# A change to a kernel

A Trainium2 kernel in raw Bass. Each change is traced through the code before it is run; then its result is given, and at the end why.

## The inputs

From the reference program:

~~~python
kernel_name = 'mk_adj_seq_d2_adj_r2_86c053'
~~~

The reference program's inputs, by name, type and shape:

~~~text
x: float32 [4096, 128]
adj: int32 [4096, 4096]
L0_gnn_w_qkv: float32 [128, 384]
L0_gnn_w_proj: float32 [128, 128]
L0_gnn_b_proj: float32 [128]
L0_gnn_w1: float32 [128, 512]
L0_gnn_b1: float32 [512]
L0_gnn_w2: float32 [512, 128]
L0_gnn_b2: float32 [128]
L0_gnn_g1: float32 [128]
L0_gnn_be1: float32 [128]
L0_gnn_g2: float32 [128]
L0_gnn_be2: float32 [128]
L1_gnn_w_qkv: float32 [128, 384]
L1_gnn_w_proj: float32 [128, 128]
L1_gnn_b_proj: float32 [128]
L1_gnn_w1: float32 [128, 512]
L1_gnn_b1: float32 [512]
L1_gnn_w2: float32 [512, 128]
L1_gnn_b2: float32 [128]
L1_gnn_g1: float32 [128]
L1_gnn_be1: float32 [128]
L1_gnn_g2: float32 [128]
L1_gnn_be2: float32 [128]
~~~

## The kernel

This version passes the check below. Parts that the changes do not touch are left out, as marked.

~~~python
from contextlib import ExitStack
import concourse.bass as bass
from concourse import mybir
ALU = mybir.AluOpType
ACT = mybir.ActivationFunctionType
AXIS = mybir.AxisListType
F32 = mybir.dt.float32
F32R = mybir.dt.float32r
BF16 = mybir.dt.bfloat16
I32 = mybir.dt.int32
U32 = mybir.dt.uint32
P = 128
N = 4096
HEADS, HD = 8, 16
PAIRS = HEADS // 2
FF = 512
LAYERS = 2
EPS = 1e-5
SCALE = HD ** -0.5
MASKED = -(2.0 ** 100)
FAR = 69.0
LOWEST = -3e38
TILE = 512
NB = N // TILE
NS = TILE // P
MT = N // P
CHUNK = 512
NC = N // CHUNK
KROWS = 3 * HD
BROWS = KROWS + 2
VW = HD + 1
A_BANKS = 3
P_SLOTS = 4
Q_SLOTS = 3
M_SLOTS = 6
N_SLOTS = 8
ADJ_SLOTS = 4
LAG = 2
LEAD = 16
PASSES = NB * 2
UNITS = NS * NC * 4
JOBS, JOB_AT = [], {}
def _turn(p):
    for pair in (p % 2 * 2, p % 2 * 2 + 1):
        JOB_AT["turn", p // 2, pair] = len(JOBS)
        JOBS.append(("turn", p, 0, 0, pair))
for _p in range(PASSES):
    for _u in range(UNITS):
        if _p > 0 and _u == 4:
            _turn(_p - 1)
        _q, _mb, _j = _u // (4 * NC), _u // 4 % NC, _u % 4
        JOB_AT["score", _p, _q, _mb, _j] = len(JOBS)
        JOBS.append(("score", _p, _q, _mb, _j))
_turn(PASSES - 1)
NJ = len(JOBS)
FIRST_JOBS = UNITS + 2 + LEAD
STEPS = PASSES * MT
def jobs_before(t):
    p, r = t // MT, t % MT
    return min(FIRST_JOBS + p * (UNITS + 2) + 4 * r + min(r, 2), NJ)
def step_of_job(j):
    return (j - FIRST_JOBS) * MT / (UNITS + 2)
def visit_jobs(v):
    p, q, mb = v // (NS * NC), v // NC % NS, v % NC
    return JOB_AT["score", p, q, mb, 0], JOB_AT["score", p, q, mb, 3]
C_QK, C_V, C_PROJ, C_W1, C_W2 = 0, 1024, 1152, 1280, 1792
C_BP, C_B2, C_G1, C_BE1, C_G2, C_BE2, C_B1 = 2304, 2432, 2560, 2561, 2562, 2563, 2564
WCOLS = 2568
S_Q, S_K, S_ONES = 0, 1, 2
def gnn_kernel(nc, x, adj, adj_t, weights, signs, ident, ident_f, out):
    ctx = ExitStack()
    with ctx:
        def sb(name, shape, dt):
            return ctx.enter_context(nc.sbuf_tensor(name, shape, dt))
        def sem(name):
            return ctx.enter_context(nc.semaphore(name))
        q_dram = nc.dram_tensor("q_dram", (NB, P, PAIRS, TILE), F32, kind="Internal").ap()
        m01_dram = nc.dram_tensor("m01_dram", (NB * MT, P, TILE), I32, kind="Internal").ap()
        mn_dram = nc.dram_tensor("mn_dram", (NB * NS * NC, P, CHUNK), BF16, kind="Internal").ap()
        mt_dram = nc.dram_tensor("mt_dram", (NB * MT, P, TILE), BF16, kind="Internal").ap()
        o_dram = nc.dram_tensor("attn_dram", (NB, P, 2, TILE), F32, kind="Internal").ap()
        idb = sb("idb", [P, P], BF16)
        idf = sb("idf", [P, P], F32)
# ... lines 84 to 88 left out
        q_t = sb("q_t", [P, Q_SLOTS, PAIRS, TILE], F32R)
        v_sb = sb("v_sb", [P, MT * HEADS * VW + 16], F32)
        v_rows = v_sb[:, 0:MT * HEADS * VW].rearrange("p (t h d) -> p t h d", t=MT, d=VW)
        adj_in = sb("adj_in", [P, ADJ_SLOTS, CHUNK], I32)
        mask01 = sb("mask01", [P, M_SLOTS, TILE], I32)
        mask_n = sb("mask_n", [P, N_SLOTS, CHUNK], BF16)
        spill = sb("spill", [P, A_BANKS, TILE], BF16)
        pmax = sb("pmax", [P, 2, NS * 4, NC], F32)
        neg = sb("neg", [P, NS * 4], F32)
        neg_hi = sb("neg_hi", [P, NS * 4], F32)
        stage = sb("stage", [P, NS * 2, P], F32)
        o_sb = sb("o_sb", [P, 2, TILE], F32)
        arena = sb("arena", [P, P_SLOTS * 4 * TILE + MT * TILE // 2], F32)
        p_buf = arena[:, 0:P_SLOTS * 4 * TILE].rearrange("p (s j c) -> p s j c", s=P_SLOTS, j=4)
        mask_t = arena[:, P_SLOTS * 4 * TILE:].bitcast(BF16).rearrange("p (s c) -> p s c", s=MT)
        at = [0]
        def carve(cols):
            a = arena[:, at[0]:at[0] + cols]
            at[0] += cols
            return a
# ... lines 109 to 127 left out
        PS = ctx.enter_context(nc.psum_tensor("PS", [P, 8, TILE], F32))
        ps_b, ps_o, ps_a = PS[:, 0:4, :], PS[:, 4, :], PS[:, 5:8, :]
        loaded, w_here, x_copied, set_up, phase_end = (
            sem("loaded"), sem("w_here"), sem("x_copied"), sem("set_up"), sem("phase_end"))
# ... lines 132 to 136 left out
        q_stored = [sem("q_stored_0"), sem("q_stored_1")]
        q_loaded = [sem(f"q_loaded_{i}") for i in range(Q_SLOTS)]
        adj_loaded = [sem(f"adj_loaded_{i}") for i in range(ADJ_SLOTS)]
        mn_stored = [sem(f"mn_stored_{i}") for i in range(N_SLOTS)]
        mn_loaded = [sem(f"mn_loaded_{i}") for i in range(N_SLOTS)]
        adjt_loaded = [sem(f"adjt_loaded_{i}") for i in range(M_SLOTS)]
        n_made, mask01_made, t_made, p_masked = sem("n_made"), sem("mask01_made"), sem("t_made"), sem("p_masked")
        m01_stored, mt_stored = [sem(f"m01_stored_{i}") for i in range(M_SLOTS)], sem("mt_stored")
        mt_loaded = [sem(f"mt_loaded_{i}") for i in range(4)]
        a_scored, a_done, neg_ready = sem("a_scored"), sem("a_done"), sem("neg_ready")
        half_added = sem("half_added")
        b_scored, b_exped, pv_done, o_kept = sem("b_scored"), sem("b_exped"), sem("pv_done"), sem("o_kept")
        o_stored = [sem("o_stored_0"), sem("o_stored_1")]
        o_loaded, o_turned, attn_ready = sem("o_loaded"), sem("o_turned"), sem("attn_ready")
        attn_turned, attn_kept, proj_ready = sem("attn_turned"), sem("attn_kept"), sem("proj_ready")
        hid_ready, gelu_done, ff_ready, x3_ready, out_stored = (
            sem("hid_ready"), sem("gelu_done"), sem("ff_ready"), sem("x3_ready"), sem("out_stored"))
        def phase_barrier(eng, n):
            eng.drain().then_inc(phase_end, 1)
            eng.wait_ge(phase_end, 5 * n)
        NV = PASSES * NS * NC
        def visit_step(v):
            return step_of_job(visit_jobs(v)[0])
        def tile_of(v):
            return v // (2 * NS * NC) * NS * NC + v % (NS * NC)
        def rows_made(L, v):
            return L == 0 and v // (NS * NC) % 2 == 0
        ROWS_MADE = [sum(rows_made(0, u) for u in range(v)) for v in range(NV + 1)]
        def rows_loads(L, v):
            before = sum(not rows_made(l, u) for l in range(L) for u in range(v % N_SLOTS, NV, N_SLOTS))
            return before + sum(not rows_made(L, u) for u in range(v % N_SLOTS, v + 1, N_SLOTS))
        def rows_stores(v):
            return sum(rows_made(0, u) for u in range(v % N_SLOTS, v + 1, N_SLOTS))
        def pooled(L, t):
            return L > 0 or t // MT % 2 == 1 or t % 2 == 1
        def made(L, t):
            return L == 0 and t // MT % 2 == 0
        POOLED = [[sum(pooled(L, u) for u in range(t)) for t in range(STEPS + 1)] for L in range(LAYERS)]
        MADE = [sum(made(0, u) for u in range(t)) for t in range(STEPS + 1)]
        def masked_before(L, t):
            return sum(POOLED[l][STEPS] for l in range(L)) + POOLED[L][t]
        def fills(L, t):
            return sum(len(range(t % M_SLOTS, STEPS, M_SLOTS)) for _ in range(L)) + t // M_SLOTS + 1
        def stores(t):
            return sum(made(0, u) for u in range(t % M_SLOTS, t + 1, M_SLOTS))
        NTT = NB * MT
        block = ctx.enter_context(nc.Block())
        @block.sync
        def _(sp):
            sp.dma_start(out.rearrange("(a b) c -> a (b c)", a=P), x.rearrange("(a b) c -> a (b c)", a=P)).then_inc(x_copied, 16)
            def x_rows(g):
                return out[g * TILE:(g + 1) * TILE, :].rearrange("(t p) c -> p t c", p=P)
            def load_adj(v):
                m, i = ROWS_MADE[v], tile_of(v)
                if m >= ADJ_SLOTS:
                    sp.wait_ge(n_made, m - ADJ_SLOTS + 1)
                sp.dma_start(adj_in[:, m % ADJ_SLOTS, :],
                             adj[i // NC * P:(i // NC + 1) * P, i % NC * CHUNK:(i % NC + 1) * CHUNK]
                             ).then_inc(adj_loaded[m % ADJ_SLOTS], 16)
            def store_rows(v):
                slot = v % N_SLOTS
                sp.wait_ge(n_made, ROWS_MADE[v + 1])
                sp.dma_start(mn_dram[tile_of(v)], mask_n[:, slot, :]).then_inc(mn_stored[slot], 16)
            def load_rows(L, v):
                slot, u = v % N_SLOTS, v - N_SLOTS
                if u >= 0:
                    sp.wait_ge(a_done, L * NJ + visit_jobs(u)[1] + 1)
                    if rows_made(L, u):
                        sp.wait_ge(mn_stored[slot], rows_stores(u) * 16)
                if L == 0:
                    u = v - NS * NC
                    sp.wait_ge(mn_stored[u % N_SLOTS], rows_stores(u) * 16)
                sp.dma_start(mask_n[:, slot, :], mn_dram[tile_of(v)]).then_inc(mn_loaded[slot], 16)
            def load_t(L, t):
                nb, s, slot = t // (2 * MT), t % MT, t % M_SLOTS
                if t >= M_SLOTS:
# ... lines 213 to 223 left out
            def store_masks(t):
                nb, s, slot = t // (2 * MT), t % MT, t % M_SLOTS
                sp.wait_ge(mask01_made, MADE[t + 1])
                sp.dma_start(m01_dram[nb * MT + s], mask01[:, slot, :]).then_inc(m01_stored[slot], 16)
                sp.wait_ge(t_made, MADE[t + 1])
                sp.dma_start(mt_dram[nb * MT + s], mask_t[:, s, :]).then_inc(mt_stored, 16)
            def load_added(L, i):
                nb, s = i // MT, i % MT
                if i >= 4:
                    sp.wait_ge(mt_loaded[i % 4], i // 4 * 16)
                if nb > 0:
                    sp.wait_ge(b_scored, L * 2 * STEPS + 2 * ((nb - 1) * 2 * MT + MT + s) + 2)
                sp.dma_start(mask_t[:, s, :], mt_dram[i]).then_inc(mt_loaded[i % 4], 16)
            def load_q(L, nb):
                if nb >= Q_SLOTS:
                    sp.wait_ge(b_scored, L * 2 * STEPS + (nb - Q_SLOTS + 1) * 4 * MT)
                slot = (L * NB + nb) % Q_SLOTS
                sp.dma_start(q_t[:, slot].rearrange("p i c -> p (i c)").bitcast(F32),
                             q_dram[nb].rearrange("p i c -> p (i c)")).then_inc(q_loaded[slot], 16)
            def store_o(L, i):
                gi = L * 2 * NB + i
                sp.wait_ge(o_kept, gi + 1)
                sp.dma_start(o_dram[i // 2, :, i % 2, :], o_sb[:, gi % 2, :]).then_inc(o_stored[gi % 2], 16)
            for L in range(LAYERS):
# ... lines 248 to 265 left out
                order = [(visit_step(v) - N_SLOTS + 1.6, "r", v) for v in range(NV) if not rows_made(L, v)]
                order += [(visit_step(v) - 6.5, "a", v) for v in range(NV) if rows_made(L, v)]
                order += [(visit_step(v) - 1.8, "w", v) for v in range(NV) if rows_made(L, v)]
                order += [(t - M_SLOTS + 2.2, "t", t) for t in range(STEPS)]
                if L == 0:
                    order += [(t - 1, "s", t) for t in range(STEPS) if made(L, t)]
                else:
                    order += [(i // MT * 2 * MT + i % MT - 8, "m", i) for i in range(NTT)]
                for nb in range(NB):
                    order.append((step_of_job(JOB_AT["score", 2 * nb, 0, 0, 0]) - 12, "q", nb))
                for i in range(2 * NB):
                    order.append(((i + 1) * MT + 4, "o", i))
                for _, kind, i in sorted(order):
                    if kind == "r":
                        load_rows(L, i)
                    if kind == "a":
                        load_adj(i)
                    if kind == "w":
                        store_rows(i)
# ... lines 285 to 296 left out
                if L == 0:
                    for slot in range(N_SLOTS):
                        sp.wait_ge(mn_stored[slot], sum(rows_made(0, v) for v in range(slot, NV, N_SLOTS)) * 16)
                    sp.wait_ge(mt_stored, NTT * 16)
                    for slot in range(M_SLOTS):
                        sp.wait_ge(m01_stored[slot], sum(made(0, u) for u in range(slot, STEPS, M_SLOTS)) * 16)
                phase_barrier(sp, 3 * L + 2)
                for g in range(NB + 1):
# ... lines 305 to 319 left out
        def _(pe):
            pe.wait_ge(set_up, 2)
            added = [0]
            def turn_normed(gx):
                pe.wait_ge(xn_ready, gx + 1)
                if gx >= 2:
                    pe.wait_ge(xn_kept, gx - 1)
                for t in range(NS):
                    mm = pe.transpose(PS[:, gx % 2, t * P:(t + 1) * P], xn[:, gx % 2, t, :], idf[:])
                mm.then_inc(xn_turned, 1)
            def project_group(gi, gx):
                pe.wait_ge(xn_kept, gx + 1)
                for i in range(2 * PAIRS):
                    k = gi * 2 * PAIRS + i
                    if k >= 4:
                        pe.wait_ge(qk_kept, k - 3)
                    pe.matmul(PS[:, 2 + i % 4, :], wts[:, C_QK + i * P:C_QK + (i + 1) * P], xn_t[:, gx % 2, :],
                              start=True, stop=True).then_inc(qk_ready, 1)
                if gi >= 2:
                    pe.wait_ge(v_kept, gi - 1)
                for t in range(NS):
                    mm = pe.matmul(PS[:, 6 + gi % 2, t * P:(t + 1) * P], xn_t[:, gx % 2, t * P:(t + 1) * P],
                                   wts[:, C_V:C_PROJ], start=True, stop=True)
                mm.then_inc(v_ready, 1)
            def project(L):
                turn_normed(2 * L * NB)
                for g in range(NB):
                    gi, gx = L * NB + g, 2 * L * NB + g
                    if g + 1 < NB:
                        turn_normed(gx + 1)
                    project_group(gi, gx)
            def a_job(L, j):
                kind, p, q, mb, i = JOBS[j]
                base, gb = L * NJ, L * NB + p // 2
                bank = ps_a[:, j % A_BANKS, :]
                if j >= A_BANKS:
                    pe.wait_ge(a_done, base + j - A_BANKS + 1)
                if kind == "score":
                    if p % 2 == 0 and q == 0 and mb == 0 and i == 0:
                        pe.wait_ge(q_loaded[gb % Q_SLOTS], (gb // Q_SLOTS + 1) * 16)
                    pair, r0 = p % 2 * 2 + i // 2, 64 * (i % 2)
                    pe.matmul(bank, q_t[r0:r0 + KROWS, gb % Q_SLOTS, pair, q * P:(q + 1) * P],
                              k_t[r0:r0 + KROWS, pair, mb * TILE:(mb + 1) * TILE], start=True, stop=True).then_inc(a_scored, 1)
                else:
                    if i % 2 == 0:
                        pe.wait_ge(neg_ready, L * PASSES + p + 1)
                    for t in range(NS):
                        mm = pe.transpose(bank[:, t * P:(t + 1) * P], stage[:, t * 2 + i % 2, :], idf[:])
                    mm.then_inc(a_scored, 1)
            def gather_v(L, t):
                quad, s = t // MT % 2, t % MT
                pe.wait_ge(b_exped, L * 2 * STEPS + 2 * t + 2)
                if pooled(L, t):
                    pe.wait_ge(p_masked, masked_before(L, t + 1))
                if s == 0:
                    done = L * 2 * NB + t // MT
                    if done > 0:
                        pe.wait_ge(o_kept, done)
                for j in range(4):
                    h = 4 * quad + j
                    mm = pe.matmul(ps_o[32 * j:32 * j + 32, :], v_sb[:, (s * HEADS + h) * VW:(s * HEADS + h) * VW + 32],
                                   p_buf[:, t % P_SLOTS, j, :], start=s == 0, stop=s == MT - 1, skip_group_check=True)
                mm.then_inc(pv_done, 1)
            def score_b(L, t, j):
                nb, quad, s = t // (2 * MT), t // MT % 2, t % MT
                r0, pair = 64 * (j % 2), 2 * quad + j // 2
                return pe.matmul(ps_b[:, j, :], k_t[r0:r0 + BROWS, pair, s * P:(s + 1) * P],
                                 q_t[r0:r0 + BROWS, (L * NB + nb) % Q_SLOTS, pair, :],
                                 start=True, stop=j >= 2 and pooled(L, t))
            def add_mask(s, j, part):
                r0 = 64 * part
                return pe.matmul(ps_b[:, j, :], idb[r0:r0 + 64, :], mask_t[r0:r0 + 64, s, :],
                                 start=False, stop=part != j % 2)
            def b_step(L, t):
                nb, quad, s = t // (2 * MT), t // MT % 2, t % MT
                jobs = range(jobs_before(t), jobs_before(t + 1))
                for j in jobs[:2]:
                    a_job(L, j)
                if L == 0:
                    pe.wait_ge(t_made, nb * MT + s + 1)
                else:
                    pe.wait_ge(mt_loaded[s % 4], (nb * MT + s) // 4 * 16 + 16)
                if t > 0:
                    pe.wait_ge(b_exped, L * 2 * STEPS + 2 * t - 1)
                if s == 0:
                    pe.wait_ge(a_done, L * NJ + JOB_AT["turn", nb, 2 * quad + 1] + 1)
                score_b(L, t, 0), score_b(L, t, 1)
                if len(jobs) >= 4:
                    add_mask(s, 0, 0), add_mask(s, 1, 1).then_inc(half_added, 1)
                    added[0] += 1
                    if t > 0:
                        pe.wait_ge(b_exped, L * 2 * STEPS + 2 * t)
                    score_b(L, t, 2), score_b(L, t, 3)
                    pe.wait_ge(half_added, added[0])
                    if pooled(L, t):
                        add_mask(s, 1, 0), add_mask(s, 0, 1).then_inc(b_scored, 2)
                        for j in jobs[2:]:
                            a_job(L, j)
                    else:
                        add_mask(s, 1, 0), add_mask(s, 0, 1).then_inc(b_scored, 1)
                        add_mask(s, 2, 0), add_mask(s, 3, 1).then_inc(half_added, 1)
                        added[0] += 1
                        for j in jobs[2:]:
                            a_job(L, j)
                        pe.wait_ge(half_added, added[0])
                        add_mask(s, 3, 0), add_mask(s, 2, 1).then_inc(b_scored, 1)
                else:
                    for j in range(2):
                        mm = pe.matmul(ps_b[:, j, :], idb[:], mask_t[:, s, :], start=False, stop=True)
                    mm.then_inc(b_scored, 1)
                    for j in jobs[2:]:
                        a_job(L, j)
                    if t > 0:
                        pe.wait_ge(b_exped, L * 2 * STEPS + 2 * t)
                    score_b(L, t, 2)
                    mm = score_b(L, t, 3)
                    if not pooled(L, t):
                        for j in range(2, 4):
                            mm = pe.matmul(ps_b[:, j, :], idb[:], mask_t[:, s, :], start=False, stop=True)
                    mm.then_inc(b_scored, 1)
                if t >= LAG:
                    gather_v(L, t - LAG)
            def attend(L):
                for j in range(FIRST_JOBS):
                    a_job(L, j)
                for t in range(STEPS):
                    b_step(L, t)
                for t in range(STEPS - LAG, STEPS):
                    gather_v(L, t)
            def turn_o(gi):
                pe.wait_ge(o_loaded, (gi + 1) * 16)
                if gi > 0:
                    pe.wait_ge(attn_kept, gi)
                    pe.wait_ge(x3_ready, gi - 1 if gi > 1 else 0)
                for t in range(NS):
                    for half in range(2):
                        i = 2 * t + half
                        mm = pe.transpose(PS[:, 1 + i // 4, (i % 4) * P:(i % 4 + 1) * P],
                                          o_in[:, half, t * P:(t + 1) * P], idf[:])
                mm.then_inc(o_turned, 1)
            def turn_attn(gi):
                pe.wait_ge(attn_ready, gi + 1)
                for t in range(NS):
                    mm = pe.transpose(PS[:, 1, t * P:(t + 1) * P], attn[:, t * P:(t + 1) * P], idf[:])
                mm.then_inc(attn_turned, 1)
            def project_attn(gi):
                pe.wait_ge(attn_kept, gi + 1)
                for t in range(NS):
                    mm = pe.matmul(PS[:, 2, t * P:(t + 1) * P], attn_t[:, t * P:(t + 1) * P],
                                   wts[:, C_PROJ:C_W1], start=True, stop=True)
                mm.then_inc(proj_ready, 1)
            def turn_normed_2(gx):
                pe.wait_ge(xn_ready, gx + 1)
                pe.wait_ge(xn_kept, gx)
                for t in range(NS):
                    mm = pe.transpose(PS[:, 0, t * P:(t + 1) * P], xn[:, gx % 2, t, :], idf[:])
                mm.then_inc(xn_turned, 1)
            def hidden(gi, gx, f):
                if f == 0:
                    pe.wait_ge(xn_kept, gx + 1)
                if gi > 0:
                    pe.wait_ge(gelu_done, gi * 4 - 3 + f)
                pe.matmul(PS[:, 4 + f, :], wts[:, C_W1 + f * P:C_W1 + (f + 1) * P], xn_t[:, gx % 2, :],
                          start=True, stop=True).then_inc(hid_ready, 1)
            def second_layer(gi):
                pe.wait_ge(gelu_done, gi * 4 + 4)
                if gi > 0:
                    pe.wait_ge(x3_ready, gi)
                for t in range(NS):
                    for f in range(4):
                        mm = pe.matmul(PS[:, 3, t * P:(t + 1) * P], g_t[:, f, t * P:(t + 1) * P],
                                       wts[:, C_W2 + f * P:C_W2 + (f + 1) * P], start=f == 0, stop=f == 3)
                mm.then_inc(ff_ready, 1)
            def feed_forward(L):
                turn_o(L * NB)
# ... lines 495 to 518 left out
        def _(act):
            act.dma_start(idb[:], ident).then_inc(loaded, 16)
            act.dma_start(idf[:], ident_f).then_inc(loaded, 16)
            act.dma_start(sgn[:], signs).then_inc(loaded, 16)
            act.wait_ge(loaded, 48)
            act.drain().then_inc(set_up, 1)
            def keep_normed(gx, bank, scale_col, bias_col):
                act.wait_ge(xn_turned, gx + 1)
                nc.scalar.activation(xn_t[:, gx % 2, :], PS[:, bank, :], ACT.Identity, bias=wts[:, bias_col:bias_col + 1],
                                     scale=wts[:, scale_col:scale_col + 1]).then_inc(xn_kept, 1)
            def round_qk(gi):
                for i in range(2 * PAIRS):
                    k = gi * 2 * PAIRS + i
                    act.wait_ge(qk_ready, k + 1)
                    if k >= 4:
                        act.wait_ge(qk_kept, k - 3)
                    dst = t1[:, i % 4, :].bitcast(F32R)
                    if i < PAIRS:
                        nc.scalar.activation(dst, PS[:, 2 + i % 4, :], ACT.Copy).then_inc(t1_ready, 1)
                    else:
                        nc.scalar.activation(dst, PS[:, 2 + i % 4, :], ACT.Identity, bias=sgn[:, S_ONES:S_ONES + 1],
                                             scale=1.0).then_inc(t1_ready, 1)
            def keep_v(gi, g):
                act.wait_ge(v_ready, gi + 1)
                nc.scalar.activation(
                    v_rows[:, g * NS:(g + 1) * NS, :, 0:HD],
                    PS[:, 6 + gi % 2, :].rearrange("p (t h d) -> p t h d", t=NS, d=HD), ACT.Copy).then_inc(v_kept, 1)
            def project(L):
                keep_normed(2 * L * NB, 0, C_G1, C_BE1)
                for g in range(NB):
                    gi, gx = L * NB + g, 2 * L * NB + g
                    if g + 1 < NB:
                        if g >= 1:
                            act.wait_ge(v_ready, gi)
                        keep_normed(gx + 1, (gx + 1) % 2, C_G1, C_BE1)
                    round_qk(gi)
                    keep_v(gi, g)
            def exp_pair(L, t, half):
                k = L * 2 * STEPS + 2 * t + half
                act.wait_ge(b_scored, k + 1)
                if half == 0 and t >= P_SLOTS:
                    act.wait_ge(pv_done, L * STEPS + t - P_SLOTS + 1)
                nc.scalar.activation(p_buf[:, t % P_SLOTS, 2 * half:2 * half + 2, :], ps_b[:, 2 * half:2 * half + 2, :],
                                     ACT.Exp, scale=SCALE).then_inc(b_exped, 1)
            def keep_o(L, i):
                gi = L * 2 * NB + i
                act.wait_ge(pv_done, L * STEPS + (i + 1) * MT)
                if gi >= 2:
                    act.wait_ge(o_stored[gi % 2], gi // 2 * 16)
                nc.scalar.copy(o_sb[:, gi % 2, :], ps_o[:, :]).then_inc(o_kept, 1)
            def mask_rows(v):
                m, slot, u = ROWS_MADE[v], v % N_SLOTS, v - N_SLOTS
                act.wait_ge(adj_loaded[m % ADJ_SLOTS], (m // ADJ_SLOTS + 1) * 16)
                if u >= 0:
                    act.wait_ge(a_done, visit_jobs(u)[1] + 1)
                    if rows_made(0, u):
                        act.wait_ge(mn_stored[slot], rows_stores(u) * 16)
                nc.scalar.activation(mask_n[:, slot, :], adj_in[:, m % ADJ_SLOTS, :].bitcast(U32), ACT.Exp,
                                     bias=far[:], scale=MASKED).then_inc(n_made, 1)
            def attend(L):
                visits = [v for v in range(NV) if rows_made(L, v)]
                made = 0
                while made < len(visits) and visit_step(visits[made]) < 3:
                    mask_rows(visits[made])
                    made += 1
                for t in range(STEPS):
                    exp_pair(L, t, 0)
                    if t > LAG and t % MT == LAG:
                        keep_o(L, t // MT - 1)
                    exp_pair(L, t, 1)
                    while made < len(visits) and visit_step(visits[made]) - 3 < t + 1:
                        mask_rows(visits[made])
                        made += 1
                keep_o(L, 2 * NB - 1)
            def keep_attn(gi):
                act.wait_ge(attn_turned, gi + 1)
                if gi > 0:
                    act.wait_ge(proj_ready, gi)
                nc.scalar.copy(attn_t, PS[:, 1, :]).then_inc(attn_kept, 1)
            def gelu(gi, f):
                if f == 0 and gi > 0:
                    act.wait_ge(ff_ready, gi)
                act.wait_ge(hid_ready, gi * 4 + f + 1)
                nc.scalar.activation(g_t[:, f, :], PS[:, 4 + f, :], ACT.Gelu_apprx_tanh,
                                     bias=wts[:, C_B1 + f:C_B1 + f + 1]).then_inc(gelu_done, 1)
            def feed_forward(L):
                keep_attn(L * NB)
                for g in range(NB):
                    gi, gx = L * NB + g, (2 * L + 1) * NB + g
                    keep_normed(gx, 0, C_G2, C_BE2)
                    for f in range(3):
                        gelu(gi, f)
                    if g + 1 < NB:
                        keep_attn(gi + 1)
                    gelu(gi, 3)
            for L in range(LAYERS):
                act.wait_ge(w_here, 16 * (L + 1))
                project(L)
                phase_barrier(act, 3 * L + 1)
                attend(L)
                phase_barrier(act, 3 * L + 2)
                feed_forward(L)
                phase_barrier(act, 3 * L + 3)
        @block.vector
        def _(dve):
            dve.memset(minus_half[:], -0.5)
            dve.memset(stage[:], 0.0)
            dve.memset(far[:], FAR)
            dve.memset(v_sb[:], 0.0)
            dve.drain()
            dve.memset(v_rows[:, :, :, HD:VW], 1.0)
            dve.drain().then_inc(set_up, 1)
            def norm_stats(src, gx):
                for t in range(NS):
                    dve.bn_stats(stats[:, t, :], src[:, t, :])
                dve.drain()
                for t in range(NS):
                    last = dve.bn_aggr(mv[:, gx % 2, t, :], stats[:, t, :])
                last.then_inc(var_ready, 1)
                dve.drain()
            def norm_rows(src, gx):
                dve.wait_ge(rstd_ready, gx + 1)
                if gx >= 2:
                    dve.wait_ge(xn_turned, gx - 1)
                for t in range(NS):
                    last = dve.tensor_scalar(xn[:, gx % 2, t, :], src[:, t, :], mv[:, gx % 2, t, 0:1],
                                             rstd[:, gx % 2, t:t + 1], ALU.subtract, ALU.mult)
                last.then_inc(xn_ready, 1)
            def split_qk(gi, g):
                for i in range(2 * PAIRS):
                    k = gi * 2 * PAIRS + i
                    dve.wait_ge(t1_ready, k + 1)
                    if i < PAIRS:
                        if i == 0 and gi >= 2:
                            dve.wait_ge(q_stored[g % 2], gi // 2 * 16)
                        dst, col = q_out[:, g % 2, i, :].bitcast(F32R), S_Q
                    else:
                        dst, col = k_t[:, i - PAIRS, g * TILE:(g + 1) * TILE], S_K
                    dve.scalar_tensor_tensor(dst, t1[:, i % 4, :], sgn[:, col:col + 1], PS[:, 2 + i % 4, :],
                                             ALU.mult, ALU.add).then_inc(qk_kept, 1)
            def project(L):
                gx0 = 2 * L * NB
                dve.wait_ge(x_loaded[gx0 % 2], (gx0 // 2 + 1) * 16)
                norm_stats(xt[:, gx0 % 2], gx0)
                for g in range(NB):
                    gi, gx = L * NB + g, gx0 + g
                    norm_rows(xt[:, gx % 2], gx)
                    if g + 1 < NB:
                        dve.wait_ge(x_loaded[(gx + 1) % 2], ((gx + 1) // 2 + 1) * 16)
                        norm_stats(xt[:, (gx + 1) % 2], gx + 1)
                    if g >= 1:
                        split_qk(gi - 1, g - 1)
                split_qk(L * NB + NB - 1, NB - 1)
            def take_max(L, j):
                _, p, q, mb, i = JOBS[j]
                v = (p * NS + q) * NC + mb
                if i == 0:
                    if rows_made(L, v):
                        dve.wait_ge(n_made, ROWS_MADE[v + 1])
                    else:
                        dve.wait_ge(mn_loaded[v % N_SLOTS], rows_loads(L, v) * 16)
                dve.wait_ge(a_scored, L * NJ + j + 1)
                dve.tensor_tensor_reduce(spill[:, j % A_BANKS, :], ps_a[:, j % A_BANKS, :], mask_n[:, v % N_SLOTS, :],
                                         1.0, LOWEST, ALU.subtract, ALU.max,
                                         pmax[:, p % 2, q * 4 + i, mb:mb + 1]).then_inc(a_done, 1)
            def split_neg(p):
                dve.drain()
                dve.tensor_reduce(neg[:], pmax[:, p % 2], AXIS.X, ALU.max, negate=True)
                dve.drain()
                dve.tensor_copy(neg_hi[:].bitcast(F32R), neg[:])
                dve.drain()
                rows = stage[:].rearrange("p g (a c) -> p g a c", a=2)
                hi, lo = rows[:, :, :, KROWS:KROWS + 1], rows[:, :, :, KROWS + 1:KROWS + 2]
                dve.tensor_copy(hi, neg_hi[:].rearrange("p (g a c) -> p g a c", a=2, c=1))
                dve.tensor_tensor(lo, neg[:].rearrange("p (g a c) -> p g a c", a=2, c=1),
                                  neg_hi[:].rearrange("p (g a c) -> p g a c", a=2, c=1), ALU.subtract)
                dve.drain().then_inc(neg_ready, 1)
            def add_neg(L, j):
                _, p, _, _, pair = JOBS[j]
                dve.wait_ge(a_scored, L * NJ + j + 1)
                rows = q_t[:, (L * NB + p // 2) % Q_SLOTS, pair, :]
                dve.tensor_tensor(rows, ps_a[:, j % A_BANKS, :], rows.bitcast(F32), ALU.add).then_inc(a_done, 1)
            def attend(L):
                for j in range(NJ):
                    if JOBS[j][0] == "score":
                        take_max(L, j)
                        if JOBS[j][2:] == (NS - 1, NC - 1, 3):
                            split_neg(JOBS[j][1])
                    else:
                        add_neg(L, j)
            x2v = x2.rearrange("p (t c) -> p t c", t=NS)
            def row_bias(col):
                return wts[:, col:col + P].rearrange("p (a c) -> p a c", a=1).broadcast_to([P, NS, P])
            def normalise(gi):
                dve.wait_ge(o_turned, gi + 1)
                rows = PS[:, 1:3, :].rearrange("p b (g d) -> p (b g) d", d=32)
                sums = rsum.rearrange("p (g d) -> p g d", d=1)
                dve.reciprocal(sums, rows[:, :, HD:HD + 1])
                dve.drain()
                if gi > 0:
                    dve.wait_ge(attn_turned, gi)
                dve.tensor_tensor(attn.rearrange("p (g d) -> p g d", d=HD), rows[:, :, 0:HD],
                                  sums.broadcast_to([P, NS * HEADS, HD]), ALU.mult).then_inc(attn_ready, 1)
            def first_half(gi, gx):
                normalise(gi)
                dve.wait_ge(x_loaded[gx % 2], (gx // 2 + 1) * 16)
                dve.tensor_tensor(x2v, xt[:, gx % 2], row_bias(C_BP), ALU.add)
                dve.drain()
                dve.wait_ge(proj_ready, gi + 1)
                dve.tensor_tensor(x2, PS[:, 2, :], x2, ALU.add)
                dve.drain()
                norm_stats(x2v, gx)
                norm_rows(x2v, gx)
            def add_output_bias():
                dve.tensor_tensor(x2_b.rearrange("p (t c) -> p t c", t=NS), x2v, row_bias(C_B2), ALU.add)
                dve.drain()
            def second_half(gi):
                dve.wait_ge(ff_ready, gi + 1)
                if gi > 0:
                    dve.wait_ge(out_stored, gi * 16)
                dve.tensor_tensor(x3, PS[:, 3, :], x2_b, ALU.add).then_inc(x3_ready, 1)
                dve.drain()
            def feed_forward(L):
                first_half(L * NB, (2 * L + 1) * NB)
                add_output_bias()
                for g in range(NB - 1):
                    first_half(L * NB + g + 1, (2 * L + 1) * NB + g + 1)
                    second_half(L * NB + g)
                    add_output_bias()
                second_half(L * NB + NB - 1)
# ... lines 749 to 757 left out
        def _(pool):
            pool.wait_ge(set_up, 2)
            def rstds(gx0):
                for g in range(NB):
                    gx = gx0 + g
                    pool.wait_ge(var_ready, gx + 1)
                    pool.tensor_scalar(ve, mv[:, gx % 2, :, 1], EPS, None, ALU.add)
                    pool.drain()
                    if gx >= 2:
                        pool.wait_ge(xn_ready, gx - 1)
                    pool.tensor_tensor(rstd[:, gx % 2, :], ve, minus_half[:], ALU.pow).then_inc(rstd_ready, 1)
                    pool.drain()
            def make_masks(t):
                nb, s, slot = t // (2 * MT), t % MT, t % M_SLOTS
                m = mask01[:, slot, :]
                pool.wait_ge(adjt_loaded[slot], fills(0, t) * 16)
                pool.tensor_scalar(m, m.bitcast(U32), 1.0, 0.0, ALU.min, ALU.max).then_inc(mask01_made, 1)
                if nb > 0:
                    pool.wait_ge(b_scored, 2 * (t - MT) + 2)
                    if s == 0:
                        pool.wait_ge(mt_stored, nb * MT * 16)
                pool.wait_ge(mask01_made, MADE[t + 1])
                pool.tensor_scalar(mask_t[:, s, :], m, -MASKED, MASKED, ALU.mult, ALU.add).then_inc(t_made, 1)
            def mask_pair(L, t):
                pool.wait_ge(b_exped, L * 2 * STEPS + 2 * t + 2)
                if made(L, t):
                    pool.wait_ge(mask01_made, MADE[t + 1])
                else:
                    pool.wait_ge(adjt_loaded[t % M_SLOTS], fills(L, t) * 16)
                p = p_buf[:, t % P_SLOTS, 2:4, :].bitcast(I32)
                m = mask01[:, t % M_SLOTS, :].rearrange("p (a c) -> p a c", a=1).broadcast_to([P, 2, TILE])
                pool.tensor_tensor(p, p, m, ALU.mult).then_inc(p_masked, 1)
            def masks(L):
                for t in range(-2, STEPS):
                    if t + 2 < STEPS and made(L, t + 2):
                        make_masks(t + 2)
                    if t >= 0 and pooled(L, t):
                        mask_pair(L, t)
            for L in range(LAYERS):
                rstds(2 * L * NB)
                phase_barrier(pool, 3 * L + 1)
                masks(L)
                phase_barrier(pool, 3 * L + 2)
                rstds((2 * L + 1) * NB)
                phase_barrier(pool, 3 * L + 3)
def kernel(**inputs):
# ... lines 804 to 809 left out
    def give(name, a):
        a = np.ascontiguousarray(a)
        arrays[f"in_{name}"] = a
        aps[name] = nc.dram_tensor(f"in_{name}", a.shape, mybir.dt.from_np(a.dtype), kind="ExternalInput").ap()
        return aps[name]
# ... lines 815 to 846 left out
    out = nc.dram_tensor("out_dram", (N, P), F32, kind="ExternalOutput").ap()
# ... lines 848 to 851 left out
~~~

## The check

Each version is built for the chip and then run in the instruction-level simulator with its race detector on. The run must end, and the outputs must be finite and agree with the reference within bounds. A version can fail by a data race, a semaphore race, a deadlock, NaN or inf, wrong values, a read of memory that it has not written, or a refusal by the build. The simulator fills memory that was never written with NaN and refuses most reads of bytes that still belong to an earlier tile.

## Change 1, to the kernel above

~~~diff
--- before.py
+++ after.py
@@ -39,30 +39,26 @@
 LEAD = 16
 PASSES = NB * 2
 UNITS = NS * NC * 4
-JOBS, JOB_AT = [], {}
-def _turn(p):
-    for pair in (p % 2 * 2, p % 2 * 2 + 1):
-        JOB_AT["turn", p // 2, pair] = len(JOBS)
-        JOBS.append(("turn", p, 0, 0, pair))
-for _p in range(PASSES):
-    for _u in range(UNITS):
-        if _p > 0 and _u == 4:
-            _turn(_p - 1)
-        _q, _mb, _j = _u // (4 * NC), _u // 4 % NC, _u % 4
-        JOB_AT["score", _p, _q, _mb, _j] = len(JOBS)
-        JOBS.append(("score", _p, _q, _mb, _j))
-_turn(PASSES - 1)
-NJ = len(JOBS)
-FIRST_JOBS = UNITS + 2 + LEAD
+NSC = PASSES * UNITS
+FIRST = UNITS + LEAD
 STEPS = PASSES * MT
-def jobs_before(t):
-    p, r = t // MT, t % MT
-    return min(FIRST_JOBS + p * (UNITS + 2) + 4 * r + min(r, 2), NJ)
-def step_of_job(j):
-    return (j - FIRST_JOBS) * MT / (UNITS + 2)
-def visit_jobs(v):
-    p, q, mb = v // (NS * NC), v // NC % NS, v % NC
-    return JOB_AT["score", p, q, mb, 0], JOB_AT["score", p, q, mb, 3]
+JOBS, SCORE_JOB, TURNS, STEP_JOBS = [], [], [], []
+def scores_before(t):
+    return min(FIRST + 4 * t, NSC)
+for _t in range(-(FIRST // 4), STEPS):
+    _j = len(JOBS)
+    for _n in range(scores_before(_t), scores_before(_t + 1)):
+        SCORE_JOB.append(len(JOBS))
+        JOBS.append(("score", _n))
+    if (_t + 3) % MT < 2 and _t >= -3:
+        TURNS.append(_t)
+        JOBS.append(("turn", len(TURNS) - 1))
+    if _t == -1:
+        FIRST_JOBS = len(JOBS)
+    if _t >= 0:
+        STEP_JOBS.append(range(_j, len(JOBS)))
+def step_of_score(n):
+    return (n - FIRST) / 4
 C_QK, C_V, C_PROJ, C_W1, C_W2 = 0, 1024, 1152, 1280, 1792
 C_BP, C_B2, C_G1, C_BE1, C_G2, C_BE2, C_B1 = 2304, 2432, 2560, 2561, 2562, 2563, 2564
 WCOLS = 2568
@@ -95,8 +91,8 @@
         spill = sb("spill", [P, A_BANKS, TILE], BF16)
         pmax = sb("pmax", [P, 2, NS * 4, NC], F32)
         neg = sb("neg", [P, NS * 4], F32)
-        neg_hi = sb("neg_hi", [P, NS * 4], F32)
-        stage = sb("stage", [P, NS * 2, P], F32)
+        idr = sb("idr", [P, P], F32R)
+        stage = sb("stage", [P, NS * 2, P], F32R)
         o_sb = sb("o_sb", [P, 2, TILE], F32)
         arena = sb("arena", [P, P_SLOTS * 4 * TILE + MT * TILE // 2], F32)
         p_buf = arena[:, 0:P_SLOTS * 4 * TILE].rearrange("p (s j c) -> p s j c", s=P_SLOTS, j=4)
@@ -143,7 +139,9 @@
         n_made, mask01_made, t_made, p_masked = sem("n_made"), sem("mask01_made"), sem("t_made"), sem("p_masked")
         m01_stored, mt_stored = [sem(f"m01_stored_{i}") for i in range(M_SLOTS)], sem("mt_stored")
         mt_loaded = [sem(f"mt_loaded_{i}") for i in range(4)]
-        a_scored, a_done, neg_ready = sem("a_scored"), sem("a_done"), sem("neg_ready")
+        a_scored, a_done = sem("a_scored"), sem("a_done")
+        neg_reduced, neg_rounded, neg_ready = sem("neg_reduced"), sem("neg_rounded"), sem("neg_ready")
+        turned, q_ready = sem("turned"), sem("q_ready")
         half_added = sem("half_added")
         b_scored, b_exped, pv_done, o_kept = sem("b_scored"), sem("b_exped"), sem("pv_done"), sem("o_kept")
         o_stored = [sem("o_stored_0"), sem("o_stored_1")]
@@ -156,7 +154,7 @@
             eng.wait_ge(phase_end, 5 * n)
         NV = PASSES * NS * NC
         def visit_step(v):
-            return step_of_job(visit_jobs(v)[0])
+            return step_of_score(4 * v)
         def tile_of(v):
             return v // (2 * NS * NC) * NS * NC + v % (NS * NC)
         def rows_made(L, v):
@@ -200,7 +198,7 @@
             def load_rows(L, v):
                 slot, u = v % N_SLOTS, v - N_SLOTS
                 if u >= 0:
-                    sp.wait_ge(a_done, L * NJ + visit_jobs(u)[1] + 1)
+                    sp.wait_ge(a_done, L * NSC + 4 * u + 4)
                     if rows_made(L, u):
                         sp.wait_ge(mn_stored[slot], rows_stores(u) * 16)
                 if L == 0:
@@ -272,7 +270,7 @@
                 else:
                     order += [(i // MT * 2 * MT + i % MT - 8, "m", i) for i in range(NTT)]
                 for nb in range(NB):
-                    order.append((step_of_job(JOB_AT["score", 2 * nb, 0, 0, 0]) - 12, "q", nb))
+                    order.append((step_of_score(2 * nb * UNITS) - 12, "q", nb))
                 for i in range(2 * NB):
                     order.append(((i + 1) * MT + 4, "o", i))
                 for _, kind, i in sorted(order):
@@ -349,23 +347,31 @@
                         turn_normed(gx + 1)
                     project_group(gi, gx)
             def a_job(L, j):
-                kind, p, q, mb, i = JOBS[j]
-                base, gb = L * NJ, L * NB + p // 2
+                kind, n = JOBS[j]
                 bank = ps_a[:, j % A_BANKS, :]
                 if j >= A_BANKS:
-                    pe.wait_ge(a_done, base + j - A_BANKS + 1)
+                    was, m = JOBS[j - A_BANKS]
+                    if was == "score":
+                        pe.wait_ge(a_done, L * NSC + m + 1)
+                    else:
+                        pe.wait_ge(q_ready, L * 2 * PASSES + m + 1)
                 if kind == "score":
-                    if p % 2 == 0 and q == 0 and mb == 0 and i == 0:
+                    p, q, mb, i = n // UNITS, n // (4 * NC) % NS, n // 4 % NC, n % 4
+                    gb = L * NB + p // 2
+                    if p % 2 == 0 and n % UNITS == 0:
                         pe.wait_ge(q_loaded[gb % Q_SLOTS], (gb // Q_SLOTS + 1) * 16)
                     pair, r0 = p % 2 * 2 + i // 2, 64 * (i % 2)
                     pe.matmul(bank, q_t[r0:r0 + KROWS, gb % Q_SLOTS, pair, q * P:(q + 1) * P],
                               k_t[r0:r0 + KROWS, pair, mb * TILE:(mb + 1) * TILE], start=True, stop=True).then_inc(a_scored, 1)
                 else:
-                    if i % 2 == 0:
-                        pe.wait_ge(neg_ready, L * PASSES + p + 1)
+                    p = n // 2
+                    pe.wait_ge(neg_ready, L * PASSES + p + 1)
+                    pe.matmul(bank, idr[:], q_t[:, (L * NB + p // 2) % Q_SLOTS, p % 2 * 2 + n % 2, :],
+                              start=True, stop=False)
                     for t in range(NS):
-                        mm = pe.transpose(bank[:, t * P:(t + 1) * P], stage[:, t * 2 + i % 2, :], idf[:])
-                    mm.then_inc(a_scored, 1)
+                        mm = pe.matmul(bank[:, t * P:(t + 1) * P], stage[:, t * 2 + n % 2, :], idr[:],
+                                       start=False, stop=t == NS - 1)
+                    mm.then_inc(turned, 1)
             def gather_v(L, t):
                 quad, s = t // MT % 2, t % MT
                 pe.wait_ge(b_exped, L * 2 * STEPS + 2 * t + 2)
@@ -392,7 +398,7 @@
                                  start=False, stop=part != j % 2)
             def b_step(L, t):
                 nb, quad, s = t // (2 * MT), t // MT % 2, t % MT
-                jobs = range(jobs_before(t), jobs_before(t + 1))
+                jobs = STEP_JOBS[t]
                 for j in jobs[:2]:
                     a_job(L, j)
                 if L == 0:
@@ -402,7 +408,7 @@
                 if t > 0:
                     pe.wait_ge(b_exped, L * 2 * STEPS + 2 * t - 1)
                 if s == 0:
-                    pe.wait_ge(a_done, L * NJ + JOB_AT["turn", nb, 2 * quad + 1] + 1)
+                    pe.wait_ge(q_ready, L * 2 * PASSES + 2 * (t // MT) + 2)
                 score_b(L, t, 0), score_b(L, t, 1)
                 if len(jobs) >= 4:
                     add_mask(s, 0, 0), add_mask(s, 1, 1).then_inc(half_added, 1)
@@ -570,22 +576,31 @@
                 m, slot, u = ROWS_MADE[v], v % N_SLOTS, v - N_SLOTS
                 act.wait_ge(adj_loaded[m % ADJ_SLOTS], (m // ADJ_SLOTS + 1) * 16)
                 if u >= 0:
-                    act.wait_ge(a_done, visit_jobs(u)[1] + 1)
+                    act.wait_ge(a_done, 4 * u + 4)
                     if rows_made(0, u):
                         act.wait_ge(mn_stored[slot], rows_stores(u) * 16)
                 nc.scalar.activation(mask_n[:, slot, :], adj_in[:, m % ADJ_SLOTS, :].bitcast(U32), ACT.Exp,
                                      bias=far[:], scale=MASKED).then_inc(n_made, 1)
+            def keep_q(L, n):
+                act.wait_ge(turned, L * 2 * PASSES + n + 1)
+                j = JOBS.index(("turn", n))
+                nc.scalar.activation(q_t[:, (L * NB + n // 4) % Q_SLOTS, n % 4, :], ps_a[:, j % A_BANKS, :],
+                                     ACT.Copy).then_inc(q_ready, 1)
             def attend(L):
                 visits = [v for v in range(NV) if rows_made(L, v)]
                 made = 0
                 while made < len(visits) and visit_step(visits[made]) < 3:
                     mask_rows(visits[made])
                     made += 1
+                keep_q(L, 0)
+                keep_q(L, 1)
                 for t in range(STEPS):
-                    exp_pair(L, t, 0)
                     if t > LAG and t % MT == LAG:
                         keep_o(L, t // MT - 1)
+                    exp_pair(L, t, 0)
                     exp_pair(L, t, 1)
+                    if t in TURNS:
+                        keep_q(L, TURNS.index(t))
                     while made < len(visits) and visit_step(visits[made]) - 3 < t + 1:
                         mask_rows(visits[made])
                         made += 1
@@ -621,8 +636,10 @@
                 phase_barrier(act, 3 * L + 3)
         @block.vector
         def _(dve):
+            dve.wait_ge(loaded, 48)
+            dve.tensor_copy(idr[:], idf[:])
             dve.memset(minus_half[:], -0.5)
-            dve.memset(stage[:], 0.0)
+            dve.memset(stage[:].bitcast(F32), 0.0)
             dve.memset(far[:], FAR)
             dve.memset(v_sb[:], 0.0)
             dve.drain()
@@ -669,43 +686,44 @@
                     if g >= 1:
                         split_qk(gi - 1, g - 1)
                 split_qk(L * NB + NB - 1, NB - 1)
-            def take_max(L, j):
-                _, p, q, mb, i = JOBS[j]
-                v = (p * NS + q) * NC + mb
+            def take_max(L, n):
+                p, q, mb, i = n // UNITS, n // (4 * NC) % NS, n // 4 % NC, n % 4
+                v, bank = n // 4, SCORE_JOB[n] % A_BANKS
                 if i == 0:
                     if rows_made(L, v):
                         dve.wait_ge(n_made, ROWS_MADE[v + 1])
                     else:
                         dve.wait_ge(mn_loaded[v % N_SLOTS], rows_loads(L, v) * 16)
-                dve.wait_ge(a_scored, L * NJ + j + 1)
-                dve.tensor_tensor_reduce(spill[:, j % A_BANKS, :], ps_a[:, j % A_BANKS, :], mask_n[:, v % N_SLOTS, :],
+                dve.wait_ge(a_scored, L * NSC + n + 1)
+                dve.tensor_tensor_reduce(spill[:, bank, :], ps_a[:, bank, :], mask_n[:, v % N_SLOTS, :],
                                          1.0, LOWEST, ALU.subtract, ALU.max,
                                          pmax[:, p % 2, q * 4 + i, mb:mb + 1]).then_inc(a_done, 1)
-            def split_neg(p):
-                dve.drain()
-                dve.tensor_reduce(neg[:], pmax[:, p % 2], AXIS.X, ALU.max, negate=True)
-                dve.drain()
-                dve.tensor_copy(neg_hi[:].bitcast(F32R), neg[:])
-                dve.drain()
-                rows = stage[:].rearrange("p g (a c) -> p g a c", a=2)
-                hi, lo = rows[:, :, :, KROWS:KROWS + 1], rows[:, :, :, KROWS + 1:KROWS + 2]
-                dve.tensor_copy(hi, neg_hi[:].rearrange("p (g a c) -> p g a c", a=2, c=1))
-                dve.tensor_tensor(lo, neg[:].rearrange("p (g a c) -> p g a c", a=2, c=1),
-                                  neg_hi[:].rearrange("p (g a c) -> p g a c", a=2, c=1), ALU.subtract)
-                dve.drain().then_inc(neg_ready, 1)
-            def add_neg(L, j):
-                _, p, _, _, pair = JOBS[j]
-                dve.wait_ge(a_scored, L * NJ + j + 1)
-                rows = q_t[:, (L * NB + p // 2) % Q_SLOTS, pair, :]
-                dve.tensor_tensor(rows, ps_a[:, j % A_BANKS, :], rows.bitcast(F32), ALU.add).then_inc(a_done, 1)
+            rows = stage[:].rearrange("p g (a c) -> p g a c", a=2)
+            hi, lo = rows[:, :, :, KROWS:KROWS + 1], rows[:, :, :, KROWS + 1:KROWS + 2]
+            neg4 = neg[:].rearrange("p (g a c) -> p g a c", a=2, c=1)
+            def reduce_max(L, p):
+                dve.wait_ge(a_done, L * NSC + (p + 1) * UNITS)
+                dve.tensor_reduce(neg[:], pmax[:, p % 2], AXIS.X, ALU.max, negate=True).then_inc(neg_reduced, 1)
+            def round_neg(L, p):
+                dve.wait_ge(neg_reduced, L * PASSES + p + 1)
+                dve.wait_ge(turned, (L * PASSES + p) * 2)
+                dve.tensor_copy(hi, neg4).then_inc(neg_rounded, 1)
+            def rest_of_neg(L, p):
+                dve.wait_ge(neg_rounded, L * PASSES + p + 1)
+                dve.tensor_tensor(lo, neg4, hi.bitcast(F32), ALU.subtract).then_inc(neg_ready, 1)
             def attend(L):
-                for j in range(NJ):
-                    if JOBS[j][0] == "score":
-                        take_max(L, j)
-                        if JOBS[j][2:] == (NS - 1, NC - 1, 3):
-                            split_neg(JOBS[j][1])
-                    else:
-                        add_neg(L, j)
+                for n in range(NSC):
+                    take_max(L, n)
+                    if n >= UNITS:
+                        if n % UNITS == 0:
+                            reduce_max(L, n // UNITS - 1)
+                        if n % UNITS == 1:
+                            round_neg(L, n // UNITS - 1)
+                        if n % UNITS == 2:
+                            rest_of_neg(L, n // UNITS - 1)
+                reduce_max(L, PASSES - 1)
+                round_neg(L, PASSES - 1)
+                rest_of_neg(L, PASSES - 1)
             x2v = x2.rearrange("p (t c) -> p t c", t=NS)
             def row_bias(col):
                 return wts[:, col:col + P].rearrange("p (a c) -> p a c", a=1).broadcast_to([P, NS, P])
~~~

### Trace

1. The diff in order.
- Header: the job table is rebuilt from NSC, FIRST, `scores_before`, SCORE_JOB, TURNS and STEP_JOBS.
- Tensors: `neg_hi` goes, `idr` [128,128] F32R comes, and `stage` becomes F32R.
- Semaphores: `a_done` and `a_scored` now count scores only. `neg_reduced`, `neg_rounded`, `turned` and `q_ready` are new.
- Sync: `load_rows` waits on `4*u+4`, and the order keys use `step_of_score`.
- PE: `a_job` turns become a matmul of `q_t` by `idr` plus four accumulating matmuls of `stage`. `b_step` takes `STEP_JOBS[t]` and waits on `q_ready`.
- ACT: `keep_q` writes `q_t`, `keep_o` moves before `exp_pair(t, 0)`, and `mask_rows` has a new count.
- DVE: `idr` is filled, `split_neg` becomes three functions spread over score trips, and `add_neg` goes.

2. Constants. NB=8, NS=4, NC=8 and MT=32 give PASSES=16, UNITS=128, NSC=2048, FIRST=144, STEPS=512. The table loop is `range(-36, 512)`. `scores_before(-36)`=0, so the first trip adds scores 0..3. Scores end at t=476, where 144+4*476 = 2048.

3. New operands. `dve.tensor_copy(idr[:], idf[:])` follows `dve.wait_ge(loaded, 48)`, which covers all three ACT-issued loads. The later `dve.drain().then_inc(set_up, 1)` precedes PE's `pe.wait_ge(set_up, 2)`, so `idr` and `stage` are written before PE reads them. `stage` is zeroed through a F32 view; `hi` and `lo` are written as F32R, and the turn matmuls have F32R on both sides. SBUF grows by 512-64 = 448 bytes per partition, and the full total cannot be formed. No refusal shows.

4. Does accumulation in the turn bank give q plus the transposed stage? The first matmul has `start=True` over all 512 columns of one bank, 2 KiB, and sets the written-bits there. The four `start=False` matmuls each add to 128 columns. The Trainium skill's PSUM page states that a matmul without the first flag adds where the bit is set. `stage.T @ idr` is the transpose, so row KROWS and KROWS+1 of each half receive hi and lo. The arithmetic holds.

5. Is the first turn reachable? For t=-3, scores through `scores_before(-2)`=136 precede turn 0. Turn 0 waits `neg_ready` >= 1. DVE runs `reduce_max`, `round_neg` and `rest_of_neg` after scores 128, 129 and 130, all issued before the turn. `round_neg` waits `turned` >= 0. ACT then runs `keep_q(0,0)` and `keep_q(0,1)` before step 0. Pre-loop `mask_rows` covers v 0..31 in layer 0, whose slots wait on `a_done` values PE reaches before the turn. The start moves.

6. Middle trip, t=29, turn 2, p=1. It waits `neg_ready` >= 2, meaning score 258 is handled; `scores_before(30)`=264 scores are issued earlier. The turn is the fifth job of the step. Its bank is reused by the third job of step 30, which waits `q_ready` >= 3. ACT supplies that after `exp_pair(29, 1)`, whose `b_scored` comes from step 29, so no cycle forms. Step 32 waits `q_ready` >= 4, met by `keep_q` at t=29 and 30.

7. Buffers around the DVE split. `round_neg` for p waits `turned` >= 2p in layer 0, so PE has read the old `hi` and `lo`. `reduce_max` waits on `a_done` for the last score of its pass, closing the read of `pmax`. `neg_reduced` and `neg_rounded` separate the DVE read-after-write pairs. The ACT write of `q_t` waits on `turned`, which PE raises after its read of those rows, and PE's matmuls complete in program order by the skill's TensorE page. These places close.

8. Last passes. Pass 15 needs its turns before step 480. At t=477, (477+3)%32=0 gives turn 30; t=478 gives turn 31. No scores are left, so the job list is one turn, run by `jobs[:2]`. `neg_ready` >= 16 is met by the final `rest_of_neg(L, PASSES - 1)`. Step 480 waits `q_ready` >= 32, reached. Correct so far.

9. How many turns does the table hold in all? The condition is `if (_t + 3) % MT < 2 and _t >= -3`, with no upper limit but the loop end 511. It matches at t = 32k-3 and 32k-2 for k=0..16. For k=16 these are 509 and 510, both below 512. TURNS therefore has 34 entries against 32 wanted, and the extra turns are n=32 and n=33 with `p = n // 2` = 16, a pass that does not exist.

10. Following turn 32 in layer 0. `STEP_JOBS[509]` holds that single turn, so `for j in jobs[:2]: a_job(L, j)` runs it first in the step. The bank wait looks at the job three earlier, score 2047, and passes. Next comes `pe.wait_ge(neg_ready, L * PASSES + p + 1)` = 17. `neg_ready` has one incrementing line, in `rest_of_neg`: p=0..14 inside the score loop (n = 130, 258, ..., 1922) and p=15 after it, 16 in total. The seventeenth increment would need layer 1.

11. Can DVE reach layer 1 to supply it? The DVE layer loop is among the lines left out. Layer 1 scores need PE to issue them, and PE is stopped before step 509 of layer 0. DVE's `take_max` needs `a_scored` beyond 2048, which only PE raises. ACT stops at `exp_pair(509, 0)` for want of `b_scored`, so it never joins the phase-2 barrier either. Nothing breaks the wait, whatever the schedule.

12. Cross-check on the counts: every layer base uses 2*PASSES=32 per layer (`L * 2 * PASSES`), while the table issues 34 turns. The printed code thus disagrees with itself, and no line skips n >= 32. `keep_q` at t=509 would likewise wait `turned` >= 33.

13. Weighing. The traced buffers, banks and early semaphores showed no earlier race or refusal. The surplus turn at step 509 waits for a count that can never arrive, and it does so on every schedule. The forecast is a hang in the last steps of layer 0's attention.

Verdict before the run: it deadlocks (chance of passing: 3 in 100).

### Result

The version deadlocked.

~~~text
DeadlockException: Deadlock detected!
simulate(): machine quiescent with 15 timeline(s) still parked — deadlock:
  Core 0: PL waits for ACT, ACT waits for PE, PE waits for DVE, DVE waits for PL.
  Core 0: PL is stuck at I-56530 (EventSemaphore, just before kernel.py:807): b_exped (Sem172) is 1018 and must be >= 1020. ACT I-40394 (Activation, kernel.py:567) would add 1, but comes 1 instruction after I-40393, where ACT is stuck; 1029 more instructions would add to it.
  Core 0: ACT is stuck at I-40393 (EventSemaphore, just before kernel.py:567): b_scored (Sem171) is 1018 and must be >= 1019. PE I-21928 (Matmult, kernel.py:434) would add 1, but comes 9 instructions after I-21918, where PE is stuck; 553 more instructions would add to it.
  Core 0: PE is stuck at I-21918 (Matmult, kernel.py:369): neg_ready (Sem167) is 16 and must be >= 17. DVE I-49393 (TensorTensor, kernel.py:713) would add 1, but comes 709 instructions after I-48553, where DVE is stuck; 15 more instructions would add to it.
  Core 0: DVE is stuck at I-48553 (EventSe
~~~

## Trying a fix

Steps 9 to 12 found this fault: `neg_ready` stays at 16 where PE needs 17, for surplus turn 32 at step 509. The message, cut after DVE, shows the rest. The repair ends the table at `2 * PASSES` turns, which also removes turn 33 and both extra `keep_q` calls.

~~~diff
--- before.py
+++ after.py
@@ -51,5 +51,5 @@
         SCORE_JOB.append(len(JOBS))
         JOBS.append(("score", _n))
-    if (_t + 3) % MT < 2 and _t >= -3:
+    if (_t + 3) % MT < 2 and _t >= -3 and len(TURNS) < 2 * PASSES:
         TURNS.append(_t)
         JOBS.append(("turn", len(TURNS) - 1))
~~~

The table keeps 32 turns, the last at t=478, so every `neg_ready`, `turned` and `q_ready` target agrees with the `L * 2 * PASSES` base. Steps 509 and 510 get empty job lists, as do other late steps, and take the `else` branch. No buffer or semaphore is added. What remains is layer 1, which the failing run never reached, and the final values after the new F32R turns; both look sound in the printed code. Chance of passing: 88 in 100.

The patched version passed the check.

The run confirms that both layers now end and that the outputs agree, though the patched version was not run on a chip. The patch cures the fault and gives up no overlap, since the two dropped turns served no pass. One reading in the forecast is false: `neg_ready` does not have the "`L * 2 * PASSES` base". PE waits on it for `L * PASSES + p + 1`; only `turned` and `q_ready` have that base.

## Why change 1 failed

The deciding rule is the code's own counting: a wait can be met only if the count so far and the increments that can still run together reach its target. A turn therefore needs a pass whose maxima `rest_of_neg` completes.

Before the change, `_turn` was called once for each pass, from the pass loop and once after it, so the table held two turns per pass by construction. The modulo test over steps lost that tie.

The skill's hang page lists unsatisfiable semaphore waits as a cause of hangs. The same wait would hang a chip (not run).

The trace in hindsight. The forecast was right, and steps 9 and 10 decided it. Step 11 also placed ACT at `exp_pair(509, 0)`, which matches the message.

One false step: step 12 says "every layer base uses 2*PASSES=32 per layer". Only `turned` and `q_ready` have that base; `neg_ready` uses `L * PASSES` and the score counters use `L * NSC`.

Step 11 noted that the DVE layer loop is left out. The result settles that doubt: DVE is parked 709 instructions before its next `neg_ready` increment. The patched version then passed with the surplus turns gone and nothing else altered.

To carry over. When a change rebuilds a job table, count its jobs over the whole range, both ends included. Compare the count that each job waits for with the increments that do not themselves depend on that job.
